# A change to a kernel

A Trainium2 kernel in Tile. Each change is traced through the code before it is run; then its result is given, and at the end why.

## The inputs

The reference program's inputs, by name, type and shape:

~~~text
x: float32 [8, 100, 512]
ctx_1024: float32 [8, 722, 512]
mask_BxS2_bk0: bool [8, 722]
g_xattn: float32 [2]
g_ffn: float32 [2]
L0_xattn_ln_x_g: float32 [512]
L0_xattn_ln_x_b: float32 [512]
L0_xattn_ln_l_g: float32 [512]
L0_xattn_ln_l_b: float32 [512]
L0_xattn_Wq: float32 [512, 1024]
L0_xattn_Wkv: float32 [512, 2048]
L0_xattn_Wout: float32 [1024, 512]
L0_xattn_ln_o_g: float32 [512]
L0_xattn_ln_o_b: float32 [512]
L0_ffn_router_w: float32 [512, 4]
L0_ffn_router_b: float32 [4]
L0_ffn_w1: float32 [4, 512, 2048]
L0_ffn_w3: float32 [4, 512, 2048]
L0_ffn_w2: float32 [4, 2048, 512]
L1_xattn_Wq: float32 [512, 512]
L1_xattn_bq: float32 [512]
L1_xattn_Wk: float32 [512, 512]
L1_xattn_bk: float32 [512]
L1_xattn_Wv: float32 [512, 512]
L1_xattn_bv: float32 [512]
L1_xattn_Wo: float32 [512, 512]
L1_xattn_bo: float32 [512]
L1_ffn_Wg: float32 [8, 512]
L1_ffn_W1: float32 [8, 1024, 512]
L1_ffn_W2: float32 [8, 1024, 512]
L1_ffn_W3: float32 [8, 512, 1024]
~~~

## The kernel

This version passes the check below. Parts that the changes do not touch are left out, as marked.

~~~python
from contextlib import ExitStack
import concourse.bass as bass
import concourse.tile as tile
from concourse import mybir
from concourse._compat import with_exitstack
from concourse.masks import make_identity
FP = mybir.dt.float32
U8 = mybir.dt.uint8
I32 = mybir.dt.int32
AF = mybir.ActivationFunctionType
ALU = mybir.AluOpType
AX = mybir.AxisListType
PSUM = bass.MemoryType.PSUM
P = 128
B = 8
S = 100
D = 512
KC = D // P
NT = B * S
HALF = NT // 2
CTX = 722
KEYS = CTX + S
# ... lines 23 to 25 left out
H1, D1 = 16, 32
STRIDE = 16
M1 = CTX // STRIDE
# ... lines 29 to 33 left out
FEW = P
FK = S + FEW
PAIRS = B // 2
WHOLE = 2 * P
EARLY0, EARLY1 = 6, 5
SLOTS0 = (2, 0, 4, (2 * NT - WHOLE + E0 * (WHOLE - 1)) // WHOLE)
SLOTS1 = (2, 4, 3, (2 * NT - 2 * EARLY1 * S // E1 + E1 * (WHOLE - 1)) // WHOLE)
LEAD = 2 * P
FMAX = 3.4028234663852886e38
CT = [(t * P, min(P, CTX - t * P)) for t in range((CTX + P - 1) // P)]
KT_ = [(t * P, min(P, KEYS - t * P)) for t in range((KEYS + P - 1) // P)]
NKT = len(KT_)
V_XG, V_XB, V_LG, V_LB, V_BQ, V_BK, V_BV = range(7)
R_OG, R_OB, R_BO = range(3)
@with_exitstack
def flamingo_gated(
# ... lines 50 to 53 left out
    ctx_heads: bass.AP,
# ... lines 55 to 75 left out
):
    nc = tc.nc
    const = ctx.enter_context(tc.tile_pool(name="const", bufs=1))
    state = ctx.enter_context(tc.tile_pool(name="state", bufs=1))
    small = ctx.enter_context(tc.tile_pool(name="small", bufs=4))
    dram = ctx.enter_context(tc.tile_pool(name="dram", bufs=1, space=bass.MemoryType.DRAM))
    ident = const.tile([P, P], FP, name="ident")
    make_identity(nc, ident)
    neg_half = const.tile([P, 8], FP, name="neg_half")
    nc.gpsimd.memset(neg_half, -0.5)
    keep = ctx.enter_context(tc.tile_pool(name="keep", bufs=1))
    k1T = keep.tile([P, H1 // 4, B * M1], FP, name="k1T")
    v1T = keep.tile([P, H1 // 4, B * M1], FP, name="v1T")
    lg0 = state.tile([S, B, E0], FP, name="lg0")
    outp = tc.alloc_tile_pool(name="a_out", bufs=1, side="right")
    wpool = tc.alloc_tile_pool(name="a_w", bufs=1)
    prep = tc.alloc_tile_pool(name="p_w", bufs=1, side="right")
    m8 = prep.tile([PAIRS, 2 * CTX], U8, name="m8")
    nc.sync.dma_start(m8, mask.rearrange("(i j) t -> i (j t)", j=2))
    xs = [state.tile([S, D], FP, tag=f"x{b}", name=f"x{b}") for b in range(B)]
    def load_x(*bs):
        for b in bs:
            nc.sync.dma_start(xs[b], x[b])
    load_x(0, 1)
    vp = const.tile([P, 7, KC], FP, name="vp")
    nc.sync.dma_start(vp, vecs_p)
# ... lines 102 to 106 left out
    wq = wpool.tile([P, KC, IN0], FP, name="wq")
    wo = outp.tile([P, IN0 // P, D], FP, name="wo")
    oT0 = outp.tile([P, IN0 // P, 2 * S], FP, name="oT0")
    wq_r = wq0.rearrange("(kc p) n -> p kc n", p=P)
    for i in range(4):
        cut = bass.ts(i, IN0 // 4)
        nc.sync.dma_start(wq[:, :, cut], wq_r[:, :, cut])
    def row(i, name, pool=const):
        t = pool.tile([S, D], FP, name=name)
# ... lines 116 to 118 left out
    bo, load_bo = row(R_BO, "bo")
# ... lines 120 to 122 left out
    def load_kv0(pool, bufs):
        wkv_r = wkv0.rearrange("(kc p) n -> p kc n", p=P)
        tiles = []
        for i in range(4):
            t = pool.tile([P, KC, 512], FP, tag=("wk", "wv")[i // 2], name="wkv", bufs=bufs)
# ... lines 128 to 142 left out
    def fold_gates():
        for v in (og, ob):
            nc.gpsimd.tensor_scalar(v, v, t_attn[0][:S], None, ALU.mult)
        nc.gpsimd.tensor_scalar(bo, bo, t_attn[1][:S], None, ALU.mult)
# ... lines 147 to 149 left out
    nc.gpsimd.affine_select(
        below, ones, pattern=[[1, P]], compare_op=ALU.is_gt, fill=0.0, base=0,
# ... lines 152 to 170 left out
    xnd = dram.tile([LEAD + NT, D], FP, name="xnd")
    xr = dram.tile([LEAD + NT, D], FP, name="xr")
    blank = const.tile([P, P], FP, name="blank")
    nc.vector.memset(blank, 0.0)
    def load_blank():
        for t in (xnd, xr, out):
            nc.sync.dma_start(
                t[:LEAD].rearrange("(p a) (k n) -> p (a k) n", p=P, n=P),
                blank.unsqueeze(1).to_broadcast([P, LEAD // P * KC, P]),
# ... lines 180 to 189 left out
    nc.gpsimd.memset(again, 1.0)
    nc.gpsimd.memset(again[:, :, 0:1], 0.0)
    def stats(src, n, mv, i):
        st = small.tile([P, 6], FP, tag="st", name="st", bufs=8)
        nc.vector.bn_stats(st[:n], src)
        nc.vector.bn_aggr(mv[:n, i, :], st[:n])
# ... lines 196 to 202 stand in the diff
        )
    lane = wpool.tile([P, 1], FP, name="lane")
    nc.gpsimd.iota(
        lane, pattern=[[0, 1]], base=0, channel_multiplier=1,
        allow_small_or_imprecise_dtypes=True,
    )
    cum = wpool.tile([PAIRS, 2 * CTX], FP, name="cum")
    most = wpool.tile([1, 1], I32, name="most")
# ... lines 211 to 219 stand in the diff
        )
        top = prep.tile([1, 1], FP, name="top")
        nc.vector.tensor_reduce(top, pm[:, :PAIRS], AX.X, ALU.max)
        nc.vector.tensor_copy(most, top)
    prep.release()
    few = nc.values_load(most, min_val=0, max_val=2 * CTX)
    def project_out(b, ps, tag, work, y_tag="y", y_bufs=1):
        oT = oT0[:, :, bass.ts(b % 2, S)]
        py = ps.tile([P, 512], FP, tag=tag, name="py")
# ... lines 229 to 236 left out
        mv = small.tile([P, 1, 2], FP, tag="mv", name="mv", bufs=6)
        stats(py[:S], S, mv, 0)
        rstd(mv, S, 0)
        y = work.tile([S, D], FP, tag=y_tag, name=f"y{b}", bufs=y_bufs)
# ... lines 241 to 243 left out
        nc.gpsimd.tensor_tensor(xs[b], xs[b], ob, ALU.add)
        nc.vector.scalar_tensor_tensor(
            xs[b], y, mv[:S, 0, 1:2], xs[b], ALU.mult, ALU.add
        )
    def route(b, ps, tag, work, w, lg, acc, copy, queue):
        mv = small.tile([P, 1, 2], FP, tag="mv", name="mv", bufs=6)
        stats(xs[b], S, mv, 0)
        rstd(mv, S, 0)
        xn = work.tile([S, D], FP, tag="xn", name=f"xn{b}", bufs=1)
        normalize(xn, xs[b], mv, S, 0)
        queue.dma_start(xnd[token_rows(b), :], xn)
        queue.dma_start(acc[token_rows(b), :], xs[b])
        pt = ps.tile([P, 512], FP, tag=tag, name="pt_r")
        for kc in range(KC):
            nc.tensor.transpose(
                pt[:, bass.ts(kc, S)], xn[:, bass.ts(kc, P)], ident[:S, :S]
            )
        xT = work.tile([P, KC * S], FP, tag="xTb", name=f"xTb{b}", bufs=1)
        copy(xT, pt[:, : KC * S])
        e = lg.shape[2]
        def logits():
            pl = pt[:S, KC * S : KC * S + e]
# ... lines 266 to 271 left out
    def over(t, e):
        return t.unsqueeze(2).to_broadcast([*t.shape, e])
# ... lines 274 to 290 left out
    def gates_0(new, lg):
        b = lg.shape[1]
        p = new("gp", [S, b, E0])
        nc.vector.tensor_tensor(p, lg, rb.unsqueeze(1).to_broadcast([S, b, E0]), ALU.add)
# ... lines 295 to 315 left out
    def pieces_of(flat):
        at = 0
        def new(name, shape):
# ... lines 319 to 326 left out
            elif len(shape) == 4:
# ... lines 328 to 330 left out
    class First:
# ... lines 332 to 337 left out
        def find(self, space, ps, tag):
            new = pieces_of(space)
# ... lines 340 to 343 left out
            yield
# ... lines 345 to 356 left out
            yield
# ... lines 358 to 366 left out
            yield
            mine = new("mine", [S, 4, E, b])
            v.tensor_tensor(
                mine, q[:S],
                one[:S, 0].unsqueeze(1).unsqueeze(3).to_broadcast([S, 4, E, b]), ALU.mult,
# ... lines 372 to 380 left out
            what = new("what", [S, b, 2])
            v.tensor_copy(what[:, :, 0], tokens[:S, :b])
            v.tensor_scalar_mul(what[:, :, 1], p4[:, 3], self.t_gate[:S])
            yield
            place = new("place", [S, b, WHOLE])
            v.tensor_tensor(
# ... lines 387 to 392 stand in the diff
                    nc.tensor.matmul(
                        pe[:, bass.ts(t, 2)], place[:, k, bass.ts(t, P)], what[:, k],
                        start=(k == 0), stop=(k == b - 1),
                    )
            yield
            both = new("both", [P, 2, 2])
# ... lines 399 to 406 left out
    first0 = First(E0, EARLY0, lg0, gates_0, t_ffn[0])
    first1 = First(E1, EARLY1, lg1, gates_1, t_ffn[1])
    def keys_values_1(weights, load, ps, tag):
        state_ = {}
        def step(c, kc):
            if (c, kc) == (0, 0):
                state_["w"] = weights()
            if kc == 0:
                state_["p"] = [ps.tile([P, 512], FP, tag=tag, name="pkv1") for _ in range(2)]
            ch = load(c, kc)
            for w, p in zip(state_["w"], state_["p"]):
                for r in range(4):
# ... lines 419 to 425 stand in the diff
                    )
            if kc == KC - 1:
                for t, p, v in zip((k1T, v1T), state_["p"], (V_BK, V_BV)):
                    nc.scalar.activation(
                        t[:, c, :], p[:, : B * M1], AF.Identity, bias=vp[:, v, c : c + 1]
                    )
# ... lines 432 to 443 stand in the diff
    def attend_to_all():
        ph = ExitStack()
        ld = ph.enter_context(tc.tile_pool(name="a_ld", bufs=3))
        kvp = ph.enter_context(tc.tile_pool(name="a_kv", bufs=1))
        work = ph.enter_context(tc.tile_pool(name="a_work", bufs=2))
        ps_mm = ph.enter_context(tc.tile_pool(name="a_mm", bufs=3, space=PSUM))
        ps_s = ph.enter_context(tc.tile_pool(name="a_s", bufs=1, space=PSUM))
        ps_t = ph.enter_context(tc.tile_pool(name="a_t", bufs=2, space=PSUM))
        ps_o = ph.enter_context(tc.tile_pool(name="a_o", bufs=1, space=PSUM))
        def prepare(b):
            kvT = kvp.tile([P, KC, KEYS], FP, tag="kvT", name=f"kvT{b}")
            m8 = ld.tile([S, CTX], U8, tag="m8", name=f"m8_{b}", bufs=2)
            nc.sync.dma_start(m8, mask[b].partition_broadcast(S))
            bias = work.tile([S, KEYS], FP, tag="bias", name=f"bias{b}")
            nc.gpsimd.tensor_scalar(bias[:, :CTX], m8, BIG, -BIG, ALU.mult, ALU.add)
            nc.gpsimd.memset(bias[:, CTX:], 0.0)
            for g0 in (0, 4):
                group = CT[g0 : g0 + 4]
                base = group[0][0]
                width = sum(n for _, n in group)
                xns = []
                for i, (t0, n) in enumerate(group):
                    ct = ld.tile([P, D], FP, tag="ct", name=f"ct{b}_{g0 + i}", bufs=4)
                    nc.sync.dma_start(ct[:n], ctx_in[b, t0 : t0 + n, :])
                    mv = small.tile([P, 1, 2], FP, tag="mv", name="mv", bufs=6)
                    stats(ct[:n], n, mv, 0)
                    rstd(mv, n, 0)
                    normalize(ct[:n], ct[:n], mv, n, 0)
                    xns.append(ct)
                for kc in range(KC):
                    pt = ps_mm.tile([P, 512], FP, tag="mm", name="pt_c")
                    for ct, (t0, n) in zip(xns, group):
                        nc.tensor.transpose(
                            pt[:, t0 - base : t0 - base + n],
                            ct[:n, bass.ts(kc, P)],
                            ident[:n, :n],
                        )
                    nc.scalar.activation(
                        kvT[:, kc, base : base + width],
                        pt[:, :width],
                        AF.Identity,
                        bias=vp[:, V_XB, kc : kc + 1],
                        scale=vp[:, V_XG, kc : kc + 1],
                    )
            la = ld.tile([S, D], FP, tag="la", name=f"la{b}", bufs=1)
            mv = small.tile([P, 1, 2], FP, tag="mv", name="mv", bufs=6)
            stats(xs[b], S, mv, 0)
            rstd(mv, S, 0)
            normalize(la, xs[b], mv, S, 0)
            mv = small.tile([P, 1, 2], FP, tag="mv", name="mv", bufs=6)
            stats(la, S, mv, 0)
            rstd(mv, S, 0)
            normalize(la, la, mv, S, 0)
            pt = ps_mm.tile([P, 512], FP, tag="mm", name="pt_l")
            for kc in range(KC):
                nc.tensor.transpose(
                    pt[:, bass.ts(kc, S)], la[:, bass.ts(kc, P)], ident[:S, :S]
                )
            for kc in range(KC):
                nc.vector.tensor_scalar(
                    kvT[:, kc, CTX:],
                    pt[:, bass.ts(kc, S)],
                    vp[:, V_LG, kc : kc + 1],
                    vp[:, V_LB, kc : kc + 1],
# ... lines 508 to 511 left out
            for g in range(2):
                pq = ps_mm.tile([P, 512], FP, tag="mm", name="pq")
                for j in range(4):
                    c = 4 * g + j
                    for kc in range(KC):
                        nc.tensor.matmul(
                            pq[:, bass.ts(j, S)],
                            wq[:, kc, bass.ts(c, P)],
                            kvT[:, kc, CTX:],
# ... lines 521 to 528 left out
            return kvT, bias, qT
        def project_k(b, kvT, c):
            kT = work.tile([P, KEYS], FP, tag="kT", name=f"kT{b}_{c}", bufs=2)
            for hf in range(2):
                pk = ps_mm.tile([P, 512], FP, tag="mm", name="pk")
                for kc in range(KC):
                    nc.tensor.matmul(
                        pk[:, :KH],
                        wk[c // 4][:, kc, bass.ts(c % 4, P)],
                        kvT[:, kc, bass.ts(hf, KH)],
# ... lines 539 to 543 left out
        def project_v(b, kvT, hf):
            v = kvp.tile([P, NKT, 512], FP, tag="v", name=f"v{b}_{hf}", bufs=2)
            for t, (k0, n) in enumerate(KT_):
                pv = ps_mm.tile([P, 512], FP, tag="mm", name="pv")
                for kc in range(KC):
                    nc.tensor.matmul(
                        pv[:n],
                        kvT[:, kc, k0 : k0 + n],
                        wv[hf][:, kc, :],
# ... lines 553 to 560 left out
        def softmax(h, qT, kT, bias, sums):
# ... lines 562 to 573 left out
            nc.vector.tensor_tensor_reduce(
                out=pr.rearrange("p (f k) -> p f k", f=2),
                in0=ps[:S, :, :KH],
                in1=bias.rearrange("p (f k) -> p f k", f=2),
                scale=-1.0,
# ... lines 579 to 583 left out
            nc.scalar.activation(
                pr, pr, AF.Exp, bias=nmax, scale=-1.0, accum_out=sums[:, h : h + 1]
            )
            return pr
        def weigh(h, pr, v, po):
            prT = work.tile([P, NKT, S], FP, tag="prT", name="prT")
            for t0, t1 in ((0, 4), (4, NKT)):
                pt = ps_t.tile([P, 512], FP, tag="t", name="ps_t")
                for t in range(t0, t1):
                    k0, n = KT_[t]
                    nc.tensor.transpose(
                        pt[:n, bass.ts(t - t0, S)], pr[:, k0 : k0 + n], ident[:S, :S]
                    )
                full = sum(KT_[t][1] == P for t in range(t0, t1))
                nc.vector.tensor_copy(
                    prT[:, t0 : t0 + full, :].rearrange("p t s -> p (t s)"),
                    pt[:, : full * S],
                )
                if t0 + full < t1:
                    n = KT_[t0 + full][1]
                    nc.scalar.copy(
                        prT[:n, t0 + full, :], pt[:n, bass.ts(full, S)]
                    )
            for t, (_, n) in enumerate(KT_):
# ... lines 608 to 614 left out
        def finish_half(b, hf, po, sums, oT):
            rs = small.tile([S, 8], FP, tag="rs", name="rs")
            nc.vector.reciprocal(rs, sums[:, bass.ts(hf, 8)])
            o = work.tile([S, 512], FP, tag="o", name=f"o{b}_{hf}")
            nc.vector.tensor_tensor(
                o.rearrange("p (h d) -> p h d", d=D0),
                po[:S].rearrange("p (h d) -> p h d", d=D0),
                rs.unsqueeze(2).to_broadcast([S, 8, D0]),
                ALU.mult,
            )
            pt = ps_t.tile([P, 512], FP, tag="t", name="ps_ot")
            for j in range(4):
                nc.tensor.transpose(
                    pt[:, bass.ts(j, S)], o[:, bass.ts(j, P)], ident[:S, :S]
                )
            nc.scalar.copy(
                oT[:, 4 * hf : 4 * hf + 4, :],
                pt[:, : 4 * S].rearrange("p (c s) -> p c s", s=S),
            )
        wk, wv = load_kv0(kvp, 2)
# ... lines 635 to 637 left out
        for b in range(B):
            kvT, bias, qT = ready
            sums = work.tile([S, H0], FP, tag="sums", name=f"sums{b}")
            oT = oT0[:, :, bass.ts(b % 2, S)]
            kT = project_k(b, kvT, 0)
            v = project_v(b, kvT, 0)
            for hf in range(2):
                po = ps_o.tile([P, 512], FP, tag="o", name=f"po{b}_{hf}")
                last = None
                for h in range(8 * hf, 8 * hf + 8):
                    pr = softmax(h, qT, kT, bias, sums)
                    if h % 2 and h + 1 < H0:
                        kT = project_k(b, kvT, h // 2 + 1)
                    if last is not None:
                        weigh(*last, v, po)
                    last = (h, pr)
                if hf == 0:
                    v_next = project_v(b, kvT, 1)
                elif b + 1 < B:
# ... lines 657 to 661 left out
            if b < EARLY0:
                project_out(b, ps_mm, "mm", work, "o", 2)
                route(b, ps_mm, "mm", work, rw, lg0, xr, nc.vector.tensor_copy, nc.gpsimd)()
        space = kvp.tile([P, NKT, 512], FP, tag="v", name="space", bufs=2)
        for _ in first0.find(space.rearrange("p t n -> p (t n)"), ps_mm, "mm"):
            pass
        for _, step in keys_values_1(
            lambda: [
# ... lines 670 to 678 stand in the diff
        ph.close()
    def attend_to_few():
        ph = ExitStack()
        ld = ph.enter_context(tc.tile_pool(name="f_ld", bufs=2))
        kvp = ph.enter_context(tc.tile_pool(name="f_kv", bufs=2))
        work = ph.enter_context(tc.tile_pool(name="f_work", bufs=2))
        ps_s = ph.enter_context(tc.tile_pool(name="f_s", bufs=1, space=PSUM))
        index = kvp.tile([P, PAIRS], I32, name="index", bufs=1)
        counts = kvp.tile([P, PAIRS, 2], FP, name="counts", bufs=1)
        idx = kvp.tile([P, PAIRS, 4], FP, name="idx", bufs=1)
        quarter = CTX // 2
        def find(i):
            for k in range(4):
                pc = ps_mm.tile([P, 512], FP, tag="mm", name="pc")
                nc.tensor.matmul(
                    pc[:, :quarter],
                    ident[:PAIRS, i : i + 1].to_broadcast([PAIRS, P]),
                    cum[:, bass.ts(k, quarter)],
                    start=True,
                    stop=True,
                )
                le = work.tile([P, quarter], FP, tag="cT", name="le")
                nc.vector.tensor_scalar(
                    le, pc[:, :quarter], lane, None, ALU.is_le, ALU.add,
                    accum_out=idx[:, i, k : k + 1],
                )
                if k % 2:
                    nc.scalar.copy(
                        counts[:, i, k // 2 : k // 2 + 1], pc[:, quarter - 1 : quarter]
                    )
            at = small.tile([P, 1], FP, tag="at", name="at")
            nc.vector.tensor_reduce(at, idx[:, i], AX.X, ALU.add)
            nc.vector.tensor_scalar(
                index[:, i : i + 1], at, float(2 * CTX - 1), float(i * 2 * CTX),
                ALU.min, ALU.add,
            )
        class Pair:
            def __init__(self, i):
                self.i = i
                self.bs = (2 * i, 2 * i + 1)
                n = S + FK
                flat = kvp.tile([P, KC * n + FEW], FP, tag="kvT", name=f"kvT{i}", bufs=1)
                self.kvT = flat[:, : KC * n].rearrange("p (k n) -> p k n", n=n)
                self.lats = [
                    flat[:, k * n : k * n + 2 * FK].rearrange("p (j k) -> p j k", j=2)[:, :, :S]
                    for k in range(KC)
                ]
# ... lines 726 to 731 stand in the diff
                    out_offset=None,
                    in_=ctx_in.rearrange("b t d -> (b t) d"),
# ... lines 734 to 749 stand in the diff
                    stats(xs[b], S, mv, j)
                rstd(mv, S, 0, 2)
                for j, b in enumerate(self.bs):
                    la = ld.tile([S, D], FP, tag=f"la{j}", name=f"la{b}", bufs=1)
                    normalize(la, xs[b], mv, S, j)
                    self.las.append(la)
                mv = small.tile([P, 2, 2], FP, tag="mv2", name="mv2", bufs=4)
                for j, la in enumerate(self.las):
                    stats(la, S, mv, j)
# ... lines 759 to 764 stand in the diff
                normalize(self.ct, self.ct, mv, P, 0)
                self.bias = []
                for j in range(2):
                    bias = work.tile([S, FK], FP, tag=f"bias{j}", name=f"bias{i}_{j}")
                    lat = bias[:, :S] if j == 0 else bias[:, FEW:]
                    own = bias[:, S:] if j == 0 else bias[:, :FEW]
                    nc.gpsimd.memset(lat, 0.0)
                    nc.gpsimd.tensor_scalar(
                        own, lanes[:S, :FEW], counts[:S, i, j : j + 1], -BIG,
                        ALU.is_ge, ALU.mult,
                    )
                    self.bias.append(bias)
                other = work.tile([S, FEW], FP, tag="cT", name=f"other{i}")
                nc.gpsimd.tensor_scalar(
                    other, lanes[:S, :FEW], counts[:S, i, 0:1], -BIG, ALU.is_lt, ALU.mult,
                )
# ... lines 781 to 805 stand in the diff
                    for kc in range(KC):
                        nc.tensor.matmul(
                            pq[:, bass.ts(i, 2 * S)].rearrange("p (j s) -> p j s", j=2),
                            wq[:, kc, bass.ts(c0 + i, P)],
                            self.lats[kc],
                            start=(kc == 0),
# ... lines 812 to 818 left out
            def keys(self, c):
                pk = ps_mm.tile([P, 512], FP, tag="mm", name="pk_f")
                for kc in range(KC):
                    nc.tensor.matmul(
                        pk[:, : S + FK],
                        wk[c // 4][:, kc, bass.ts(c % 4, P)],
                        self.kvT[:, kc],
# ... lines 826 to 828 left out
                nc.scalar.copy(self.kT[:, c], pk[:, : S + FK])
            def values(self, t, hf):
                k0, n = ((0, S), (S, FEW), (FK, S))[t]
                pv = ps_mm.tile([P, 512], FP, tag="mm", name="pv_f")
                for kc in range(KC):
                    nc.tensor.matmul(
                        pv[:n],
                        self.kvT[:, kc, k0 : k0 + n],
                        wv[hf][:, kc, :],
# ... lines 838 to 841 left out
        def softmax(p, c):
            ps = ps_s.tile([P, 2, 512], FP, tag="s", name="ps_sf")
            for j in range(2):
                for r in range(2):
                    rows = bass.ts(r, D0)
                    nc.tensor.matmul(
                        ps[:S, r, bass.ts(j, FK)],
                        p.qT[rows, c, j, :],
                        p.kT[rows, c, bass.ds(j * S, FK)],
# ... lines 851 to 853 left out
            pr = work.tile([S, 2, 2, FK], FP, tag="pr", name="pr_f")
            sm = small.tile([S, 2, 2], FP, tag="smf", name="sm_f")
            for j in range(2):
                for r in range(2):
                    nmax = small.tile([S, 1], FP, tag="nmaxf", name="nmax", bufs=8)
                    nc.vector.tensor_tensor_reduce(
                        out=pr[:, r, j],
                        in0=ps[:S, r, bass.ts(j, FK)],
                        in1=p.bias[j],
                        scale=-1.0,
# ... lines 864 to 868 left out
                    nc.scalar.activation(
                        pr[:, r, j], pr[:, r, j], AF.Exp, bias=nmax, scale=-1.0,
# ... lines 871 to 873 left out
            nc.vector.tensor_tensor(
                pr, pr, sm.unsqueeze(3).to_broadcast([S, 2, 2, FK]), ALU.mult
            )
            return c, pr
        def weigh(p, c, pr, po):
            pl = ps_t.tile([P, 512], FP, tag="tl", name="ps_tl")
            pc = ps_t.tile([P, 512], FP, tag="tc", name="ps_tc")
            for r in range(2):
                for j in range(2):
                    lat = pr[:, r, j, :S] if j == 0 else pr[:, r, j, FEW:]
                    nc.tensor.transpose(
                        pl[:S, bass.ts(2 * r + j, S)], lat, ident[:S, :S]
                    )
            for r in range(2):
                for j in range(2):
                    own = pr[:, r, j, S:] if j == 0 else pr[:, r, j, :FEW]
                    nc.tensor.transpose(
                        pc[:, bass.ts(2 * r + j, S)], own, ident[:S, :S]
# ... lines 892 to 912 left out
                        start=False,
                        stop=True,
                        skip_group_check=True,
                    )
        ps_mm = ph.enter_context(tc.tile_pool(name="f_mm", bufs=3, space=PSUM))
        ps_t = ph.enter_context(tc.tile_pool(name="f_t", bufs=1, space=PSUM))
# ... lines 919 to 927 stand in the diff
                find(1)
        fold_gates()
        kv1 = keys_values_1(
            lambda: [
# ... lines 932 to 938 stand in the diff
        for i in range(PAIRS):
            fill = before
            following = None
            if i + 1 < PAIRS:
# ... lines 943 to 957 stand in the diff
            whole = sum(cost for cost, _ in fill)
            done = cost = 0
            last = po = None
            n = IN0 // P
            def finish(c, pr):
                nonlocal po
                if c % 2 == 0:
                    po = ps_o.tile([P, 512], FP, tag="o", name="po_f")
                weigh(pair, c, pr, po)
# ... lines 967 to 970 left out
            for c in range(n):
                now = softmax(pair, c)
                while done < len(fill) and cost < whole * (c + 1) / n:
                    cost += fill[done][0]
                    fill[done][1]()
                    done += 1
                if last is not None:
# ... lines 978 to 980 left out
            before = [
                (6.9, lambda b=b: project_out(b, ps_mm, "mm", work)) for b in pair.bs
            ]
            routes = [
                (1.6, lambda b=b: route(b, ps_mm, "mm", work, rw, lg0, xr, nc.vector.tensor_copy, nc.gpsimd)()) for b in pair.bs
            ]
            pair = following
# ... lines 988 to 996 left out
    def weight(tag, src, bufs=2):
        t = wts.tile([P, 4, 512], FP, tag=tag, name=tag, bufs=bufs)
        if len(src.shape) == 3:
            nc.sync.dma_start(t, src.rearrange("o (c p) n -> p (o c) n", p=P))
        else:
            nc.sync.dma_start(t, src.rearrange("(c p) n -> p c n", p=P))
        return t
    def dispatch(E, slots, first, wk_, ps_pool):
        n192, n128, _, n256 = slots
# ... lines 1006 to 1011 left out
        yield
# ... lines 1013 to 1032 left out
        yield
        def vec(name, k=1):
            return wk_.tile([P, k, E], FP, tag=name, name=name)
        def halved(dst, src, bits, name):
            i = wk_.tile(list(src.shape), I32, tag=name, name=name)
            v.tensor_copy(i, src)
            v.tensor_scalar(i, i, bits, None, ALU.logical_shift_right)
            v.tensor_copy(dst, i)
# ... lines 1041 to 1055 left out
        def running(k, src):
            v.tensor_tensor_scan(ends[:, k], src, zeros[:, :E], 0.0, ALU.add, ALU.add)
# ... lines 1058 to 1064 left out
        yield
# ... lines 1066 to 1085 left out
        yield
# ... lines 1087 to 1089 left out
        v.tensor_tensor(
            row, upto[:S].rearrange("p e b -> p b e"),
            first.taken[:S].unsqueeze(1).to_broadcast([S, B, E]), ALU.subtract,
# ... lines 1093 to 1101 left out
        yield
        hl = wk_.tile([S, 2, 2, B], FP, tag="hl", name="hl")
        for k in range(2):
            t = wk_.tile([S, 2, B, E], FP, tag="pick", name="pick")
            v.tensor_tensor(
                t, s12, at2[:, k].unsqueeze(1).to_broadcast([S, 2, B, E]), ALU.mult
# ... lines 1108 to 1112 left out
        yield
        def wide(t, n):
            return t.rearrange("p c b -> p (c b)").unsqueeze(2).to_broadcast([S, 2 * B, n])
        of = wk_.tile([S, 2 * B, 2, n], FP, tag="of", name="of")
        v.tensor_tensor(
            of[:, :, 0], wide(hl[:, 0], n),
            lanes[:S, :n].unsqueeze(1).to_broadcast([S, 2 * B, n]), ALU.is_equal,
        )
        v.tensor_tensor(of[:, :, 1], of[:, :, 0], wide(g, n), ALU.mult)
        v.tensor_tensor(
            of[:, :, 0], of[:, :, 0],
            tokens[:S].unsqueeze(2).to_broadcast([S, 2 * B, n]), ALU.mult,
# ... lines 1125 to 1127 left out
        group = D // P
        for h in range(2 * B // group):
            place = wk_.tile([S, group, P], FP, tag="xn", name="place")
            v.tensor_tensor(
                place, at3[:, bass.ts(h, group)],
                lanes[:S, :P].unsqueeze(1).to_broadcast([S, group, P]), ALU.is_equal,
# ... lines 1134 to 1142 left out
            if h % 2:
                yield
        m = n192 + n128 + n256
        plan = wk_.tile([1, m + 1], FP, tag="plan", name="plan")
        k0 = 0
# ... lines 1148 to 1171 left out
    class Mixture:
# ... lines 1173 to 1185 left out
        def fetch(self, rows, k0, T, upto=B):
            xts = []
            for k in range(k0, k0 + (T + P - 1) // P):
                xt = ein.tile([P, D], FP, tag="xt", name="xt", bufs=4)
                nc.gpsimd.indirect_dma_start(
                    out=xt,
                    out_offset=None,
                    in_=xnd[: LEAD + upto * S],
                    in_offset=bass.IndirectOffsetOnAxis(ap=rows[:, k : k + 1], axis=0),
                )
                xts.append(xt)
            return xts
        def begin_rows(self):
            self.xts = self.fetch(self.first.rows, 0, WHOLE, self.first.early)
# ... lines 1200 to 1202 left out
        def run(self, before, late, ahead, pace):
# ... lines 1204 to 1208 left out
            ps = ph.enter_context(tc.tile_pool(name="e_ps", bufs=2, space=PSUM))
# ... lines 1210 to 1212 left out
            def transposed(xts):
                xT = ein.tile([P, KC, WHOLE], FP, tag="xTs", name="xTs", bufs=2)
                for t, xt in enumerate(xts):
                    pt = ps.tile([P, 512], FP, tag="m", name="pt_s")
                    for kc in range(KC):
                        nc.tensor.transpose(
                            pt[:, bass.ts(kc, P)], xt[:, bass.ts(kc, P)], ident
                        )
                    nc.vector.tensor_copy(
                        xT[:, :, bass.ts(t, P)], pt.rearrange("p (k s) -> p k s", s=P)
                    )
                return xT
            def slot(e, w0, T, xT, rows, gate, k0, step, before_last):
                cuts = [(t, min(P, T - t)) for t in range(0, T, P)]
                pys = [ps.tile([P, 512], FP, tag="y", name="py_e") for _ in cuts]
# ... lines 1228 to 1238 left out
                for fg in range(F // FG):
                    w1, w3, w2 = w0 if fg == 0 and w0 else self.weights(e, fg)
                    hT = hid.tile([P, FG // P, WHOLE], FP, tag="hT", name="hT")
                    for i in range(FG // P):
# ... lines 1243 to 1259 left out
                        step()
                    if last is not None:
                        down(*last)
                    last = (fg, hT, w2)
                following = before_last()
                down(*last)
                earlier = None
                for i, ((c, n), py) in enumerate(zip(cuts, pys)):
                    k = k0 + i
                    y = wk_.tile([P, D], FP, tag="ye", name="ye")
# ... lines 1270 to 1279 left out
                    if earlier is not None:
                        tc.declare_no_dep(
                            add.ins, earlier.ins, reason="rows of one slot are different"
                        )
                    earlier = add
                return following
            rest = {}
            def steps():
                yield from before(ps, dw)
                logits = []
                for b in late:
# ... lines 1291 to 1295 left out
                    yield
                for step in logits:
                    step()
                    yield
                rest["plan"] = yield from dispatch(E, self.slots, first, dw, ps)
                rest["xts"] = self.fetch(rest["plan"][0], 0, sizes[0])
            todo = steps()
            for _ in range(ahead):
                next(todo)
            def ready():
                while "xts" not in rest:
                    next(todo)
                return transposed(rest["xts"])
            xT = slot(
                self.e, self.w0, WHOLE, transposed(self.xts), first.rows, first.gate, 0,
                lambda: [next(todo, None) for _ in range(pace)], ready,
# ... lines 1312 to 1317 left out
            def one(j, xT, before_last):
                return slot(
                    self.expert(plan[0:1, j : j + 1]), None, sizes[j], xT, rows, gate,
                    firsts[j], lambda: next(todo, None), before_last,
                )
            for j in range(whole + always):
                xts = None
                if j + 1 < whole + always:
                    xts = self.fetch(rows, firsts[j + 1], sizes[j + 1])
                xT = one(j, xT, lambda: transposed(xts) if xts else None)
            for _ in todo:
                pass
            def further(j):
                if j < n256:
                    with tc.If(n > j):
                        k = whole + j
                        one(k, transposed(self.fetch(rows, firsts[k], sizes[k])), lambda: None)
# ... lines 1335 to 1337 left out
    wq_1 = kv1.tile([P, KC, D], FP, name="wq_1")
    wo_1 = kv1.tile([P, KC, D], FP, name="wo_1")
    apart = [
        [kv1.tile([P, H1 // 4, 4, M1], FP, name=f"apart{k}{i}") for i in range(2)]
        for k in "kv"
    ]
    mix = Mixture(F0, SLOTS0, first0, rw, xr, f0_w1, f0_w3, f0_w2)
    mix.begin_rows()
    mix.begin_weights()
    for t in apart[0] + apart[1]:
        nc.gpsimd.memset(t, 0.0)
    load_square(wq_1, wq1)
    load_square(wo_1, wo1)
    def last_outputs(ps, work):
# ... lines 1352 to 1358 stand in the diff
    with ExitStack() as ph:
        att = ph.enter_context(tc.tile_pool(name="c_att", bufs=1))
        wk_ = ph.enter_context(tc.tile_pool(name="c_wk", bufs=2))
        ps_s = ph.enter_context(tc.tile_pool(name="c_s", bufs=2, space=PSUM))
        ps_t = ph.enter_context(tc.tile_pool(name="c_t", bufs=2, space=PSUM))
        ps_o = ph.enter_context(tc.tile_pool(name="c_o", bufs=1, space=PSUM))
        mix = Mixture(F1, SLOTS1, first1, wg, out, f1_w1, f1_w2, f1_w3)
        xT = att.tile([P, KC, NT], FP, name="xT1")
        qT = att.tile([P, KC, NT], FP, name="q1T")
        heads = (S, 2, 8, M1)
# ... lines 1369 to 1375 stand in the diff
            for kc in range(KC):
                nc.tensor.transpose(
                    pt[:, 0, bass.ts(kc, S)], xn[:, bass.ts(kc, P)], ident[:S, :S]
                )
            nc.scalar.copy(
# ... lines 1381 to 1386 stand in the diff
                nc.tensor.matmul(
                    pq[:, :HALF],
                    wq_1[:, kc, bass.ts(c, P)],
                    xT[:, kc, bass.ts(hf, HALF)],
                    start=(kc == 0),
                    stop=(kc == KC - 1),
                )
            nc.scalar.activation(
                qT[:, c, bass.ts(hf, HALF)], pq[:, :HALF], AF.Identity,
                bias=vp[:, V_BQ, c : c + 1],
            )
        def set_apart(b):
            keys, tmp = apart[0][b % 2], apart[1][b % 2]
            for t, src, copy in (
                (keys, k1T, nc.gpsimd.tensor_copy), (tmp, v1T, nc.scalar.copy)
            ):
                for r in range(4):
                    rows = bass.ts(r, D1)
                    copy(t[rows, :, r, :], src[rows, :, bass.ts(b, M1)])
            vals = wk_.tile([2 * M1, H1 // 4, 2, 2 * D1], FP, tag="vals", name="vals")
            for h in range(2):
                pt = ps_t.tile([P, 512], FP, tag="t", name="pt_v")
                for c in range(H1 // 4):
                    nc.tensor.transpose(
                        pt[: 2 * M1, bass.ts(c, P)],
                        tmp[:, c, 2 * h : 2 * h + 2, :].rearrange("p r k -> p (r k)"),
                        ident,
                    )
                nc.scalar.copy(
                    vals[:, :, h, :],
                    pt[: 2 * M1].rearrange("p (c n) -> p c n", c=4)[:, :, bass.ts(h, 2 * D1)],
                )
            return keys, vals
        def scores_1(b, keys):
            ps = ps_s.tile([P, 2, 512], FP, tag="s", name="ps_s1")
            for c in range(H1 // 4):
                nc.tensor.matmul(
                    ps[:S, c // 2, bass.ts(c % 2, 4 * M1)],
# ... lines 1425 to 1429 left out
            sv = ps[:S, :, : 8 * M1].rearrange("p a (h k) -> p a h k", h=8)
# ... lines 1431 to 1433 left out
            nc.vector.tensor_tensor(
                pr, sv, mx.unsqueeze(3).to_broadcast(list(heads)), ALU.subtract
            )
            nc.scalar.activation(pr, pr, AF.Exp, scale=D1 ** -0.5)
            return pr
        def divide_1(pr):
# ... lines 1440 to 1442 left out
            nc.vector.tensor_tensor(
                pr, pr, sm.unsqueeze(3).to_broadcast(list(heads)), ALU.mult
            )
        def transposed_1(pr):
            flat = pr.rearrange("p a h k -> p (a h k)")
            prT = wk_.tile([2 * M1, H1 // 2, S], FP, tag="prT1", name="prT1")
            for g in range(2):
                pt = ps_t.tile([P, 512], FP, tag="t", name="ps_t1")
                for i in range(4):
                    nc.tensor.transpose(
                        pt[: 2 * M1, bass.ts(i, S)],
                        flat[:, bass.ts(4 * g + i, 2 * M1)],
                        ident[:S, :S],
                    )
                nc.scalar.copy(
                    prT[:, bass.ts(g, 4), :].rearrange("p c s -> p (c s)"),
                    pt[: 2 * M1, : 4 * S],
                )
            return prT
        def weigh_1(vals, prT):
            po = ps_o.tile([P, 512], FP, tag="o", name="po1")
            for c in range(H1 // 4):
# ... lines 1465 to 1476 left out
        def project_1(b, oT):
# ... lines 1478 to 1486 left out
            nc.vector.scalar_tensor_tensor(
                xs[b], py[:S], t_attn[1][:S], xs[b], ALU.mult, ALU.add
            )
        half = B // 2
        keys, vals = set_apart(0)
        for b in range(half):
# ... lines 1493 to 1514 stand in the diff
                    b - 1, ps_t, "t", wk_, wg, lg1, out, nc.scalar.copy, nc.sync
                )
            oT = weigh_1(vals, prT)
# ... lines 1518 to 1524 stand in the diff
            if logits is not None:
# ... lines 1526 to 1537 stand in the diff
    import numpy as np
    import concourse.bacc as bacc
    from concourse.bass_utils import run_bass_kernel_spmd
    a = {k: np.asarray(v) for k, v in inputs.items()}
    def columns(*names):
        return np.stack([a[n].reshape(KC, P).T for n in names], axis=1)
    ctx_heads = (
# ... lines 1545 to 1551 stand in the diff
        "ctx": a["ctx_1024"],
        "ctx_heads": ctx_heads,
        "mask": a["mask_BxS2_bk0"],
        "gates": np.concatenate([a["g_xattn"], a["g_ffn"]]),
        "vecs_p": columns(
            "L0_xattn_ln_x_g", "L0_xattn_ln_x_b", "L0_xattn_ln_l_g",
# ... lines 1558 to 1589 left out
    args.append(nc.dram_tensor("out_dram", (LEAD + NT, D), FP, kind="ExternalOutput").ap())
# ... lines 1591 to 1593 left out
    return r.results[0]["out_dram"][LEAD:].reshape(B, S, D)
~~~

## The check

Each version is built for the chip and then run in the instruction-level simulator with its race detector on. The run must end, and the outputs must be finite and agree with the reference within bounds. A version can fail by a data race, a semaphore race, a deadlock, NaN or inf, wrong values, a read of memory that it has not written, or a refusal by the build. The simulator fills memory that was never written with NaN and refuses most reads of bytes that still belong to an earlier tile. Tile gives a tile its slot at its first write; tiles of one tag take their slots in the order in which the code first writes them, while other ready work may be reordered; a deadlock over slots is found when the kernel is built.

## Change 1, to the kernel above

~~~diff
--- before.py
+++ after.py
@@ -196,7 +196,7 @@
     def rstd(mv, n, i, k=1):
         v = mv[:n, i : i + k, 1:2]
         nc.gpsimd.tensor_scalar(v, v, EPS, None, ALU.add)
-        nc.gpsimd.tensor_tensor(v, v, neg_half[:n, :k].unsqueeze(2), ALU.pow)
+        return nc.gpsimd.tensor_tensor(v, v, neg_half[:n, :k].unsqueeze(2), ALU.pow)
     def normalize(dst, src, mv, n, i):
         nc.vector.tensor_scalar(
             dst, src, mv[:n, i, 0:1], mv[:n, i, 1:2], ALU.subtract, ALU.mult
@@ -211,9 +211,7 @@
     with ExitStack() as ph:
         ps_c = ph.enter_context(tc.tile_pool(name="p_ps", bufs=1, space=PSUM))
         nc.vector.tensor_copy(cum, m8)
-        zero = prep.tile([PAIRS, 2 * CTX], FP, name="zero")
-        nc.gpsimd.memset(zero, 0.0)
-        nc.vector.tensor_tensor_scan(cum, cum, zero, 0.0, ALU.add, ALU.add)
+        nc.vector.tensor_tensor_scan(cum, cum, cum, 0.0, ALU.add, ALU.max)
         pm = ps_c.tile([1, 512], FP, name="pm")
         nc.tensor.transpose(
             pm[:, :PAIRS], cum[:, 2 * CTX - 1 : 2 * CTX], ident[:PAIRS, :PAIRS]
@@ -387,6 +385,7 @@
                 place, over(rank, WHOLE),
                 lanes[:S].unsqueeze(1).to_broadcast([S, b, WHOLE]), ALU.is_equal,
             )
+            yield
             pe = ps.tile([P, 512], FP, tag=tag, name="pe_f")
             for t in range(2):
                 for k in range(b):
@@ -419,7 +418,7 @@
                     nc.tensor.matmul(
                         p[bass.ts(r, D1), : B * M1],
                         w[:, kc, bass.ts(4 * c + r, D1)],
-                        ch[:, r, : B * M1],
+                        ch[:, r],
                         start=(kc == 0),
                         stop=(kc == KC - 1),
                         skip_group_check=True,
@@ -432,12 +431,18 @@
         for c in range(H1 // 4):
             for kc in range(KC):
                 yield 1.3, lambda c=c, kc=kc: step(c, kc)
-    def load_heads(t, c, kc):
-        nc.sync.dma_start(
-            t[:, :, : B * M1],
-            ctx_heads[bass.ts(c, 4), bass.ts(kc, P), :].rearrange("h p n -> p h n"),
-        )
-        return t
+    def load_heads(pool):
+        spare_ = wq.rearrange("p k n -> p (k n)").rearrange("p (i n) -> p i n", i=2)
+        def load(c, kc):
+            if kc < 2:
+                t = pool.tile([P, KC, 512], FP, tag="wv", name="ch", bufs=2)
+                t = t.rearrange("p k n -> p (k n)")
+            else:
+                t = spare_[:, kc - 2]
+            t = t[:, : 4 * B * M1].rearrange("p (r n) -> p r n", r=4)
+            nc.sync.dma_start(t, ctx_heads[c, kc])
+            return t
+        return load
     def load_square(t, src):
         nc.sync.dma_start(t, src.rearrange("(c p) n -> p c n", p=P))
         return t
@@ -670,9 +675,7 @@
                 load_square(kvp.tile([P, KC, 512], FP, tag="wk", name="wkv1", bufs=2), w)
                 for w in (wk1, wv1)
             ],
-            lambda c, kc: load_heads(
-                kvp.tile([P, KC, 512], FP, tag="wv", name="ch", bufs=2), c, kc
-            ),
+            load_heads(kvp),
             ps_mm, "mm",
         ):
             step()
@@ -726,6 +729,8 @@
                 self.qT = kvp.tile([P, IN0 // P, 2, S], FP, tag="qT", name=f"qT{i}")
                 self.kT = kvp.tile([P, IN0 // P, S + FK], FP, tag="kT", name=f"kT{i}")
                 self.v = kvp.tile([P, 3, IN0], FP, tag="v", name=f"v{i}")
+            def fetch(self):
+                i = self.i
                 self.ct = ld.tile([P, D], FP, tag="ct", name=f"ct{i}", bufs=1)
                 nc.gpsimd.indirect_dma_start(
                     out=self.ct,
@@ -734,16 +739,16 @@
                     in_offset=bass.IndirectOffsetOnAxis(ap=index[:, i : i + 1], axis=0),
                 )
             def steps(self):
-                yield 1.4, self.inputs
+                yield 0.9, self.latents
                 for c in range(0, IN0 // P, 2):
                     yield 2.7, lambda c=c: self.queries(c)
+                yield 0.5, self.context
                 for c in range(IN0 // P):
                     yield 2.2, lambda c=c: self.keys(c)
                 for t in range(3):
                     for hf in range(2):
                         yield 3.5, lambda t=t, hf=hf: self.values(t, hf)
-            def norms(self):
-                i = self.i
+            def norm_latents(self):
                 self.las = []
                 mv = small.tile([P, 2, 2], FP, tag="mv2", name="mv2", bufs=4)
                 for j, b in enumerate(self.bs):
@@ -759,6 +764,8 @@
                 rstd(mv, S, 0, 2)
                 for j, la in enumerate(self.las):
                     normalize(la, la, mv, S, j)
+            def norm_context(self):
+                i = self.i
                 mv = small.tile([P, 1, 2], FP, tag="mv", name="mv", bufs=6)
                 stats(self.ct, P, mv, 0)
                 rstd(mv, P, 0)
@@ -781,25 +788,26 @@
                 nc.gpsimd.tensor_tensor(
                     self.bias[1][:, :FEW], self.bias[1][:, :FEW], other, ALU.add
                 )
-            def inputs(self):
-                for src, n, k0, g, o in (
-                    (self.las[0], S, 0, V_LG, V_LB),
-                    (self.las[1], S, FK, V_LG, V_LB),
-                    (self.ct, P, S, V_XG, V_XB),
-                ):
-                    pt = ps_mm.tile([P, 512], FP, tag="mm", name="pt_f")
-                    for kc in range(KC):
-                        nc.tensor.transpose(
-                            pt[:, bass.ts(kc, n)], src[:, bass.ts(kc, P)], ident[:n, :n]
-                        )
-                    for kc in range(KC):
-                        nc.scalar.activation(
-                            self.kvT[:, kc, k0 : k0 + n],
-                            pt[:, bass.ts(kc, n)],
-                            AF.Identity,
-                            bias=vp[:, o, kc : kc + 1],
-                            scale=vp[:, g, kc : kc + 1],
-                        )
+            def features(self, src, n, k0, g, o, eng):
+                pt = ps_mm.tile([P, 512], FP, tag="mm", name="pt_f")
+                for kc in range(KC):
+                    nc.tensor.transpose(
+                        pt[:, bass.ts(kc, n)], src[:, bass.ts(kc, P)], ident[:n, :n]
+                    )
+                for kc in range(KC):
+                    dst = self.kvT[:, kc, k0 : k0 + n]
+                    part = pt[:, bass.ts(kc, n)]
+                    scale, bias = (vp[:, v, kc : kc + 1] for v in (g, o))
+                    if eng is nc.scalar:
+                        nc.scalar.activation(dst, part, AF.Identity, bias=bias, scale=scale)
+                    else:
+                        nc.vector.tensor_scalar(dst, part, scale, bias, ALU.mult, ALU.add)
+            def latents(self):
+                for j in range(2):
+                    eng = nc.vector if self.i == 0 and j == 1 else nc.scalar
+                    self.features(self.las[j], S, j * FK, V_LG, V_LB, eng)
+            def context(self):
+                self.features(self.ct, P, S, V_XG, V_XB, nc.scalar)
             def queries(self, c0):
                 pq = ps_mm.tile([P, 512], FP, tag="mm", name="pq_f")
                 for i in range(2):
@@ -919,9 +927,11 @@
         ps_o = ph.enter_context(tc.tile_pool(name="f_o", bufs=1, space=PSUM))
         wk, wv = load_kv0(kvp, 2)
         load_rest()
+        pair = Pair(0)
+        pair.norm_latents()
         find(0)
-        pair = Pair(0)
-        pair.norms()
+        pair.fetch()
+        pair.norm_context()
         for k, (_, step) in enumerate(pair.steps()):
             step()
             if k == IN0 // P // 2:
@@ -932,7 +942,7 @@
                 load_square(kvp.tile([P, KC, 512], FP, tag="wk", name="wkv1"), w)
                 for w in (wk1, wv1)
             ],
-            lambda c, kc: load_heads(kvp.tile([P, KC, 512], FP, tag="wv", name="ch"), c, kc),
+            load_heads(kvp),
             ps_mm, "mm",
         )
         before, routes = [], []
@@ -943,15 +953,17 @@
                 if i:
                     find(i + 1)
                 following = Pair(i + 1)
-                following.norms()
+                following.fetch()
+                following.norm_latents()
+                following.norm_context()
                 fill = fill + list(following.steps())
             else:
                 space = kvp.tile([P, IN0 // P, S + FK], FP, tag="kT", name="space")
-                find = first0.find(space.rearrange("p c n -> p (c n)"), ps_mm, "mm")
+                choice = first0.find(space.rearrange("p c n -> p (c n)"), ps_mm, "mm")
                 kv = list(kv1)
                 fill = fill + kv[:4] + routes + kv[4:6]
                 for step in kv[6:12]:
-                    fill += [(0.5, lambda: next(find, None)), step]
+                    fill += [(0.5, lambda: next(choice, None)), step]
                 fill += kv[12:]
                 routes = []
             fill = fill + routes
@@ -1352,7 +1364,7 @@
         for b in range(EARLY0, B):
             project_out(b, ps, "m", work)
             yield
-    mix.run(last_outputs, range(EARLY0, B), 3, 1)
+    mix.run(last_outputs, range(EARLY0, B), 2, 1)
     outp.release()
     for b in range(B):
         nc.sync.dma_start(xs[b], xr[token_rows(b), :])
@@ -1369,7 +1381,7 @@
         def normed(b):
             mv = small.tile([P, 1, 2], FP, tag="mv", name="mv", bufs=6)
             stats(xs[b], S, mv, 0)
-            rstd(mv, S, 0)
+            root = rstd(mv, S, 0)
             xn = ein.tile([P, D], FP, tag="xt", name=f"xn1_{b}", bufs=4)[:S]
             normalize(xn, xs[b], mv, S, 0)
             pt = ps_s.tile([P, 2, 512], FP, tag="s", name="pt_x")
@@ -1381,6 +1393,7 @@
                 xT[:, :, bass.ts(b, S)],
                 pt[:, 0, : KC * S].rearrange("p (k s) -> p k s", s=S),
             )
+            return root
         def queries_1(hf, c):
             pq = ps_t.tile([P, 512], FP, tag="t", name="pq1")
             for kc in range(KC):
@@ -1493,22 +1506,18 @@
             normed(b)
         for c in range(KC):
             queries_1(0, c)
-            normed(half + c)
+            root = normed(half + c)
         pr = scores_1(0, keys)
         for c in range(KC):
             queries_1(1, c)
         divide_1(pr)
         find = first1.find(xT.rearrange("p k n -> p (k n)"), ps_t, "t")
-        def look(b, n):
-            if b > EARLY1:
-                for _ in range(n):
-                    next(find, None)
         following = set_apart(1)
         for b in range(B):
-            nc.gpsimd.tensor_tensor(xs[b], xs[b], bo, ALU.add)
+            with tc.issue_after(root.ins):
+                nc.gpsimd.tensor_tensor(xs[b], xs[b], bo, ALU.add)
             after = scores_1(b + 1, following[0]) if b + 1 < B else None
             prT = transposed_1(pr)
-            look(b, 1)
             logits = None
             if b:
                 logits = route(
@@ -1518,7 +1527,11 @@
             if after is not None:
                 divide_1(after)
                 vals = following[1]
-            look(b, 1)
+            if b == EARLY1 + 1:
+                next(find)
+            elif b > EARLY1 + 1:
+                next(find)
+                next(find)
             project_1(b, oT)
             if b + 2 < B:
                 following = set_apart(b + 2)
@@ -1526,12 +1539,13 @@
                 logits()
             if b == EARLY1:
                 next(find)
+            elif b == EARLY1 + 1:
                 next(find)
-            if b == EARLY1 + 1:
-                look(b, 1)
                 mix.begin_weights()
+            elif b > EARLY1 + 1:
+                next(find)
             pr = after
-        look(B, 6)
+        next(find, None)
         mix.begin_rows()
     mix.run(lambda ps, work: iter(()), range(B - 1, B), 0, 2)
 def kernel(**inputs):
@@ -1545,7 +1559,8 @@
         a["ctx_1024"][:, : M1 * STRIDE]
         .reshape(B, M1, STRIDE, D)
         .transpose(2, 3, 0, 1)
-        .reshape(STRIDE, D, B * M1)
+        .reshape(H1 // 4, 4, KC, P, B * M1)
+        .transpose(0, 2, 3, 1, 4)
     )
     arrays = {
         "x": a["x"],
~~~

### Trace

1. The diff, hunk by hunk.
 - `rstd` returns its last GpSimd instruction.
 - The scan of `cum` drops the `zero` tile and uses `cum` three times, with `add` then `max`.
 - `First.find` gains a `yield` between `place` and `pe`.
 - `keys_values_1` reads `ch[:, r]`. `load_heads` becomes a closure over tag `wv` for kc < 2 and halves of `wq` for kc 2 and 3, with both callers changed.
 - `Pair` is split into `fetch`, `norm_latents`, `norm_context`, `features`, `latents` and `context`, with reordered `steps`.
 - The generator `find` in `attend_to_few` is renamed `choice`.
 - `mix.run(last_outputs, ..., 3, 1)` becomes 2.
 - `normed` returns `root`, and the `bo` adds sit in `tc.issue_after(root.ins)`.
 - The `look` calls become bare `next(find)` calls, the last one `next(find, None)`.
 - The host's `ctx_heads` is transposed.

2. Scan. The old form was state = (x + state) + 0. The new form is max(x + state, x). The state starts at 0.0 and the mask values are not negative, so x + state >= x and the maximum leaves the sum. Trips with x = 1, 0, 1 give 1, 1, 2. Element i is read by both streams before it is written, and later elements are untouched. All operands start at partition 0, so the different-quadrant hazard does not arise. The values are unchanged.

3. `load_heads` sizes. M1 = 722 // 16 = 45 and B * M1 = 360, so four heads are 1440 floats. A `wv` tile flattens to 4 * 512 = 2048 floats. H0 and D0 are in lines left out, but `finish_half` uses 8 heads per 512 columns and `tag=("wk","wv")[i // 2]` with four 512-column tiles implies two of each, so IN0 = 1024. Then `wq` is 4096 floats, halved to 2048, and 1440 fits. Both views have shape [P, 4, 360]. The host view goes (4, 4, 4, 128, 360) to (c, kc, p, r, n), so `ctx_heads[c, kc]` is [P, 4, 360] and head 4c + r is preserved. `ch[:, r]` is [P, 360], matching the output.

4. Is `wq` still wanted when it is overwritten? In `attend_to_all` the key/value steps come after the batch loop. In the few path, Pair(3) runs `queries` in the fill of i = 2, and the kv steps are filled in at i = 3. Every `wq` read precedes the first DMA into it in program order, and Tile orders the write after them. Reuse at c = 1 waits for the c = 0 matmuls in the same way. This closes.

5. `Pair`. `Pair(0)` and `norm_latents` need only `xs`. `find(0)` writes `index[:, 0:1]` and `counts` before `fetch` and `norm_context` read them. Steps k = 0..8 are latents, queries c = 0, 2, 4, 6, context, and then keys. `queries` reads only `lats`, the columns 0..99 and 228..327 that `latents` writes with k0 = 0 and FK = 228. `context` writes 100..227 before the first `keys`. The VectorE form of `features` takes one PSUM input and two [P, 1] scalars and writes SBUF, which is legal. For later pairs, `ct` with `bufs=1` was last read by the previous `context`, already traced. This closes.

6. `issue_after`. `root` is the last `normed` result, for batch 7, and is issued before the loop. The adds come later on the same GpSimd queue, so the edge points backward and no cycle forms.

7. The yields of `First.find`. The printed ones fall after lines 340 to 343, after 345 to 356, after 358 to 366, after `what`, after `place` (new), and after the `pe` matmuls. That is at least 6, where at least 5 were there before. The code after the last printed one starts with `both = new("both", [P, 2, 2])`. Nothing reads the `pe` products before that point, so the rows and gates that depend on them can only be produced there.

8. Calls in layer 1. At b = 5 there is one `next`. At b = 6 there is one before `project_1` and one at the end, total 3. At b = 7 there are two and one, total 6. Then `next(find, None)` is the seventh. With six yields, the sixth call stops after the matmuls and the seventh runs `both` to the end. The bare calls do not raise, and `begin_rows` follows the finished generator. This accounting fits exactly six yields.

9. Calls in `attend_to_all`: `for _ in first0.find(...)` exhausts the generator whatever the count.

10. Calls in `attend_to_few`: `for step in kv[6:12]: fill += [(0.5, lambda: next(choice, None)), step]`. There are 4 * 4 = 16 kv steps, so the slice holds six and the calls number six. With five yields the sixth call reached the end. With six yields:
 - call 1 stops at yield 1;
 - call 3 stops at yield 3;
 - call 4 stops after `what`;
 - call 5 stops after `place`;
 - call 6 runs the `pe` matmuls and stops at the yield before `both`.
No seventh call is printed.

11. Could an unseen line drain it? The generator is now named `choice`, and the lines left out of this function are unchanged by the diff. A drain there would have named the old `find`, which is now the helper function and cannot be advanced. `before` and `routes` do not touch it either. Any further hidden yield only makes the shortfall larger.

12. Consequence. On this path the segment that turns `pe` into `first0`'s rows and gates is never emitted. Afterwards `mix.begin_rows()` runs `self.fetch(self.first.rows, 0, WHOLE, self.first.early)`, and `indirect_dma_start` takes offsets from `rows[:, k : k + 1]`. Its only writer is in the other branch, so at run time those bytes were never written. The gather reads the fill as row indices, before any gate reaches an output.

13. `mix.run` with 2 advances `last_outputs` over batches 6 and 7, and the remaining steps come from `todo` later. `ready` still drives it until `"xts"` exists. This closes.

14. Weighing. The scan, the `wq` reuse, the pair split and the issue edge all close. The extra yield matches the layer 1 calls but leaves six calls for a generator that now needs seven in `attend_to_few`. That is independent of schedule and depends only on the mask taking the few path, for which the kernel is plainly tuned. The expected first failure is the indirect gather reading unwritten row indices.

Verdict before the run: it reads memory that it has not written, or goes out of bounds (chance of passing: 9 in 100).

### Result

The version read memory that it had not written, or went out of bounds.

~~~text
RuntimeError: Attempt to read data for sbuf tensor f_rows4_182 (id: 46) accessed memory that's uninitialized
~~~

## Trying a fix

Steps 10 and 12 found this fault: `choice` gets six calls and needs seven. The sbuf tensor `f_rows4_182` (id 46) is likely `first0.rows`, whose writer comes after the last `yield`. A seventh call is needed in the few path; layer 1 already has seven.

~~~diff
--- before.py
+++ after.py
@@ -963,7 +963,7 @@
                 kv = list(kv1)
                 fill = fill + kv[:4] + routes + kv[4:6]
-                for step in kv[6:12]:
+                for step in kv[6:13]:
                     fill += [(0.5, lambda: next(choice, None)), step]
-                fill += kv[12:]
+                fill += kv[13:]
                 routes = []
             fill = fill + routes
~~~

The seventh call comes before `kv[12]` and runs the code from `both` on, so the rows and gates are written; all 16 key/value steps remain. Across `kv[11]`, `pe` and the two `pkv1` tiles fill the three `mm` slots, but that step takes no new tile, and `pe` is read before `kv[12]` takes two. What remains is a fault the first one hid, in the `wq` reuse or in layer 1. Chance of passing: 86 in 100.

The patched version passed the check.

The run confirms the seventh `next(choice, None)` and, with it, the writing of the rows; the patched version was not run on a chip. The patch cures the fault: the last segment of `First.find` is now emitted before `kv[12]`. It gives up no part of the change. Most of the code after `both`, and the writer of `first0.rows`, are in left-out lines, on which the try rested.

## Why change 1 failed

The rule that decides the case comes from the code: a generator with six yields reaches its end at the seventh `next`, and a segment that is never reached emits no instruction. Before the change there were five printed yields, so the six calls from `kv[6:12]` ran the tail as well.

A chip would be harmed too: no instruction on this path writes the indices, so the gather would follow leftover bytes, and the Trainium skill's page on debugging hangs names invalid addresses as a cause of DMA aborts. Not run on a chip.

The trace in hindsight. The forecast before the run was right. Step 10 decided it, on the recount of steps 7 and 8: 1 call at b = 5, 2 at b = 6, 3 at b = 7 and the seventh after the loop.

Steps 7, 11 and 12 rested on left-out lines: the tail of `find` and the rest of `attend_to_few`. The pass with one more call bears them out. Step 14 guessed that the few path is the one taken, and the failure supports this. The patched version keeps the in-place scan, the `wq` reuse, the pair split and `issue_after`, so those closures stand in the simulator on the few path; the `wq` reuse in `attend_to_all` is not shown to have been run.

To carry over. When a change adds a `yield` to a generator advanced by a fixed number of `next` calls, recount the calls at every caller. Too few `next` calls raise nothing, with or without the default `None`, and whatever the last segment writes is then missing.
